# A change to a kernel

A Trainium2 kernel in raw Bass. Each change is traced through the code before it is run; then its result is given, and at the end why.

## The inputs

The reference program's inputs, by name, type and shape:

~~~text
L0_attn_x: float32 [4, 2048, 256]
L0_attn_c_attn_w: float32 [768, 256]
L0_attn_c_attn_b: float32 [768]
L0_attn_q2l_w: float32 [32, 16]
L0_attn_q2l_b: float32 [32]
L0_attn_kv2l_w: float32 [32, 16]
L0_attn_kv2l_b: float32 [32]
L0_attn_l2o_w: float32 [16, 32]
L0_attn_l2o_b: float32 [16]
L0_attn_wqk_w: float32 [32, 32]
L0_attn_wqk_b: float32 [32]
L0_attn_cproj_w: float32 [256, 256]
L0_attn_cproj_b: float32 [256]
L0_ffn_rw1: float32 [256, 1024]
L0_ffn_rb1: float32 [1024]
L0_ffn_rw2: float32 [1024, 8]
L0_ffn_rb2: float32 [8]
L0_ffn_ew1: float32 [8, 256, 1024]
L0_ffn_eb1: float32 [8, 1024]
L0_ffn_ew2: float32 [8, 1024, 256]
L0_ffn_eb2: float32 [8, 256]
~~~

## The kernel

This version passes the check below. Parts that the changes do not touch are left out, as marked.

~~~python
from contextlib import ExitStack
import numpy as np
import concourse.bass as bass
from concourse import mybir
F32 = mybir.dt.float32
F32R = mybir.dt.float32r
BF16 = mybir.dt.bfloat16
U32 = mybir.dt.uint32
ALU = mybir.AluOpType
ACT = mybir.ActivationFunctionType
AX = mybir.AxisListType
P = 128
B, T, C = 4, 2048, 256
N = B * T
H, HD, L = 16, 16, 32
HG = P // L
G = H // HG
CH = 512
NC = T // CH
TT = CH // P
KC = C // P
SLOTS = B * G
SCALE = float(L) ** -0.5
# ... lines 24 to 37 left out
def project_heads(nc, a, d):
    NU = NC * G
    LAG = 2
    OPS = 4
    with ExitStack() as ctx:
# ... lines 43 to 77 left out
        v_tok = sb("v_tok", [P, 2, TT, H, L])
# ... lines 79 to 125 left out
        def chunks(c, per, plus=0, bufs=1):
            return c[0] * (NC // bufs * per) + (c[1] // G // bufs * per + plus)
# ... lines 128 to 136 left out
        def has_chunk(c, ahead):
            return not isinstance(c[0], int) or c[1] // G + ahead < B * NC
        @block.gpsimd
        def _(pool):
            def load(chunk, buf):
                pool.dma_start(xt[:, buf], xt_src[chunk]).then_inc(xt_in[buf], 16)
            def low_x(c):
                buf = c[1] // G % 2
                more = has_chunk(c, 2)
                if more:
                    nxt = c[0] * NC + (c[1] // G + 2)
# ... lines 148 to 166 left out
        def _(sp):
# ... lines 168 to 184 left out
            for i in range(2):
                sp.wait_ge(parts_out[i], 16 * B * NU // 2 + FREE)
                sp.wait_ge(v_out[i], 16 * G * B * NC // 2 + FREE)
# ... lines 188 to 243 left out
        def _(act):
# ... lines 245 to 250 left out
            def finish(c):
                par = c[1] % 2
                act.wait_ge(fin_q_ready, units(c, 1, 1 + OPS))
                act.wait_ge(parts_out[par], units(c, 16, FREE, bufs=2))
                act.wait_ge(parts_done, units(c, 1, 1))
                nc.scalar.activation(q_full[:, par], fin_q[:], ACT.Identity, bias=b_qk[:], scale=SCALE)
                nc.scalar.activation(parts[:, par, 0], fin_q[:], ACT.Identity, bias=b_qk[:],
                                     scale=SCALE).then_inc(q_done, 1)
                act.wait_ge(k_full_done, units(c, 1, 1 + FREE))
                nc.scalar.activation(parts[:, par, 2], k_full[:, par], ACT.Copy).then_inc(k_high_done, 1)
# ... lines 261 to 277 left out
        def _(dve):
# ... lines 279 to 298 left out
            def rope(c):
                g, par = c[1] % G, c[1] % 2
                at = slice(c[1] // G % NC * CH, (c[1] // G % NC + 1) * CH)
                outs = ((0, b_q, cos, turned[:, par, 0]), (0, b_q, sin, turned[:, par, 1]),
                        (1, b_k, cos, k_cos[:, c[1] % OPS]), (1, b_k, sin, turned[:, par, 2]))
                for i, (x, bias, table, dst) in enumerate(outs):
# ... lines 305 to 308 left out
                    nc.vector.scalar_tensor_tensor(dst, lat[par][x][:], bias[:, g:g + 1], table[:, at],
                                                   ALU.add, ALU.mult).then_inc(roped, 1)
            def finish(c):
                par = c[1] % 2
                dve.wait_ge(fin_k_ready, units(c, 1, 1 + OPS))
                dve.wait_ge(k_high_done, units(c, 1, 1))
                nc.vector.tensor_tensor(k_full[:, par], fin_k[:], k_cos[:, c[1] % OPS], ALU.add).then_inc(k_full_done, 1)
            def low_parts(c):
                par = c[1] % 2
                dve.wait_ge(q_done, units(c, 1, 1 + FREE))
                nc.vector.tensor_tensor(parts[:, par, 1], q_full[:, par], parts[:, par, 0].bitcast(F32), ALU.subtract)
                dve.wait_ge(k_high_done, units(c, 1, 1 + 2))
                nc.vector.tensor_tensor(parts[:, par, 3], k_full[:, par], parts[:, par, 2].bitcast(F32),
# ... lines 322 to 346 left out
KS = [(s, c, kt) for s in range(SLOTS) for c in range(NC) for kt in range(TT * (c + 1))]
MU = [(s, c, j, t, kb) for s in range(SLOTS) for c in range(NC) for j in range(HG) for t in range(TT) for kb in range(c + 1)]
NK, NS, NU = len(KS), HG * len(KS), len(MU)
CHUNKS = SLOTS * NC
# ... lines 351 to 358 left out
def chunk_of(s, c):
    return s * NC + c
# ... lines 361 to 368 left out
FIRST_STEP = [KS.index((n // NC, n % NC, 0)) for n in range(CHUNKS)]
LAST_STEP = FIRST_STEP[1:] + [NK]
UNITS_THROUGH = [1 + max(u for u in range(NU) if chunk_of(*MU[u][:2]) == n) for n in range(CHUNKS)]
class Order:
    MODE, DRAIN = 0.112, 0.17
    def __init__(self):
        self.units_before_score = [0] * NS
# ... lines 376 to 383 left out
        self.reduced, self.exped, self.weighed = [0.0] * NU, [0.0] * NS, [0.0] * NK
        self.masked, self.read, self.divided = {}, {}, {}
        self.rows, self.parts_due = {}, []
        while self.h < NS or self.w < NK or self.turned < CHUNKS:
            self.step()
    def starts(self):
        free, tiled = self.now + self.MODE * self.tiled, self.now + self.MODE * (not self.tiled)
        at = {}
        u, h, w = self.u, self.h, self.w
        if u < NU and chunk_of(*MU[u][:2]) - chunk_of(*KS[min(h, NS - 1) // HG][:2]) <= QBUF - 2:
            at["unit"] = max(free, self.reduced[u - MAXB] if u >= MAXB else 0.0)
        if h < NS and h // HG - PROBS < w:
# ... lines 396 to 400 left out
        if w < NK and HG * (w + 1) <= h:
            s, c, kt = KS[w]
            n = chunk_of(s, c)
            if kt or n == 0 or n - 1 in self.divided:
                at["weigh"] = max(tiled, self.exped[HG * w + HG - 1], self.masked.get(w, 0.0),
# ... lines 406 to 410 left out
        at = self.starts()
# ... lines 412 to 457 left out
        wait = 0.13 if on_diagonal(u) and ready > self.vector else 0.0
# ... lines 459 to 470 left out
    def score(self, start):
# ... lines 472 to 480 left out
        if h % HG == HG - 1 and kt >= TT * c:
            self.pool = max(self.pool, self.exped[h] + 0.1) + 0.64
            self.masked[k] = self.pool + 0.05
# ... lines 484 to 493 left out
def attend(nc, a, d):
    ROWS = 2 * HG * TT
    PUT = 16 * 2 * P // L
    LOAD = 16 * 7
    with ExitStack() as ctx:
# ... lines 499 to 501 left out
        k_st = sb("k_st", [98, 2, NC, HG, CH], F32R)
        v_st = sb("v_st", [P, 2, NC, TT, HG * L])
# ... lines 504 to 507 left out
        partial_max = sb("partial_max", [P, 2, HG * TT, NC])
# ... lines 509 to 518 left out
        ones_set = sem("ones_set")
        loaded = [sem(f"loaded{c}") for c in range(NC)]
# ... lines 521 to 528 left out
        masked = sem("masked")
# ... lines 530 to 538 left out
        qk_src = d["qk"].rearrange("s c f (j p) n -> s c f p j n", p=L)
# ... lines 540 to 542 left out
        def _(sp):
            def load(n):
                g, c = divmod(n, NC)
                if g >= 2:
                    sp.wait_ge(weighted, LAST_STEP[chunk_of(g - 2, NC - 1)])
                    sp.wait_ge(unit_scored, UNITS_THROUGH[chunk_of(g - 1, NC - 2)] + 1)
                if n >= QBUF:
                    sp.wait_ge(weighted, LAST_STEP[n - QBUF])
                for dst, f in ((q_st[0:L, n % QBUF], 0), (q_st[L:2 * L, n % QBUF], 0), (q_st[2 * L:3 * L, n % QBUF], 1),
                               (k_st[0:L, g % 2, c], 2), (k_st[L:2 * L, g % 2, c], 3), (k_st[2 * L:3 * L, g % 2, c], 2)):
                    sp.dma_start(dst.bitcast(F32), qk_src[g, c, f]).then_inc(loaded[c], 16)
                sp.dma_start(v_st[:, g % 2, c], d["v"][g, c]).then_inc(loaded[c], 16)
            def put_shift(n):
                sp.wait_ge(rows_ready, n + 1)
                for part in range(2):
                    row = q_st[3 * L + part:3 * L + part + 1, n % QBUF].rearrange("w j (t n) -> w (j t) n", n=P)
                    for at in range(0, P, L):
                        rows = slice(at + part * HG * TT, at + (part + 1) * HG * TT)
                        sp.dma_start(row[:, :, at:at + L].bitcast(F32), max_rows[rows, n % 2]).then_inc(shift_in[n % 2], 16)
            def store_y(n):
                g, c = divmod(n, NC)
                b, col = g // G, g % G * (HG * HD)
                sp.wait_ge(y_done, n + 1)
                sp.dma_start(d["y"][b, c, :, :, col:col + HG * HD],
                             y[:, n % 2].rearrange("p t j e -> p t (j e)")).then_inc(y_out[n % 2], 16)
            load(0)
            sp.dma_start(edge[:], a["edge"]).then_inc(consts_in, 16)
            sp.dma_start(ident[:], a["ident"]).then_inc(consts_in, 16)
            for c in range(1, NC):
                load(c)
            put_next = store_next = 0
            load_next = NC
            for h in range(NS):
                while put_next < CHUNKS and ORDER.units_before_score[h] >= min(UNITS_THROUGH[put_next] + 2, NU):
                    put_shift(put_next)
                    put_next += 1
                while store_next < CHUNKS and ORDER.scores_before_turn[store_next] + STORE_AFTER <= h:
                    store_y(store_next)
                    store_next += 1
                g, c = divmod(load_next, NC)
                if load_next < CHUNKS and h == HG * FIRST_STEP[chunk_of(g - 1, 0)] + 12 + 24 * c:
                    load(load_next)
                    load_next += 1
            for n in range(put_next, CHUNKS):
                put_shift(n)
            for n in range(store_next, CHUNKS):
                store_y(n)
            for i in range(2):
                sp.wait_ge(y_out[i], 16 * CHUNKS // 2)
        @block.tensor
        def _(pe):
            def max_unit(u):
                g, c, j, t, kb = MU[u]
                n = chunk_of(g, c)
                if j == 0 and t == 0 and kb == 0:
                    pe.wait_ge(loaded[c], LOAD * (g + 1))
                if u >= MAXB:
                    pe.wait_ge(unit_reduced, u - MAXB + 1)
                width = CH if kb < c else (t + 1) * P
                nc.tensor.matmul(max_ps[u % MAXB][:, 0:width], q_st[0:3 * L, n % QBUF, j, t * P:(t + 1) * P],
                                 k_st[0:3 * L, g % 2, kb, j, 0:width], start=True, stop=True).then_inc(unit_scored, 1)
            def score(h):
                k, j = divmod(h, HG)
                g, c, kt = KS[k]
                n = chunk_of(g, c)
                if kt == 0 and j == 0:
                    pe.wait_ge(shift_in[n % 2], PUT * (n // 2 + 1))
                if h >= SCOREB:
                    pe.wait_ge(exped, h - SCOREB + 1)
                q0 = max(kt - TT * c, 0) * P
                nc.tensor.matmul(score_ps[h % SCOREB][:, q0:CH],
                                 k_st[:, g % 2, kt // TT, j, (kt % TT) * P:(kt % TT + 1) * P],
                                 q_st[:, n % QBUF, j, q0:CH], start=True, stop=True).then_inc(scored, 1)
            def weigh(k):
                g, c, kt = KS[k]
                n = chunk_of(g, c)
                pe.wait_ge(exped, HG * (k + 1))
                if kt >= TT * c:
                    pe.wait_ge(masked, n * TT + (kt - TT * c) + 1)
                if kt == 0 and n:
                    pe.wait_ge(y_done, n)
                q0 = max(kt - TT * c, 0) * P
                for j in range(HG):
                    last = nc.tensor.matmul(acc[j * L:(j + 1) * L, q0:CH],
                                            v_st[:, g % 2, kt // TT, kt % TT, j * L:(j + 1) * L],
                                            probs[:, k % PROBS, j, q0:CH], start=(kt == 0),
                                            stop=(kt == TT * (c + 1) - 1), skip_group_check=True)
                last.then_inc(weighted, 1)
            def turn_sums(n):
                pe.wait_ge(acc_read, n + 1)
                for t in range(TT):
# ... lines 634 to 640 stand in the diff
                    weigh_next = weighed < NK and ORDER.scores_before_weighing[weighed] == h
                    turn_next = (turned < CHUNKS and ORDER.scores_before_turn[turned] == h
                                 and ORDER.weighed_before_turn[turned] == weighed)
                    if turn_next:
                        units = ORDER.units_before_turn[turned]
                    elif weigh_next:
                        units = ORDER.units_before_weighing[weighed]
                    else:
                        units = ORDER.units_before_score[h] if h < NS else NU
                    for u in range(u, units):
                        max_unit(u)
                    u = units
                    if turn_next:
                        turn_sums(turned)
                        turned += 1
                    elif weigh_next:
                        weigh(weighed)
# ... lines 658 to 663 stand in the diff
        def _(act):
            def read_acc(n):
                act.wait_ge(weighted, LAST_STEP[n])
                if n >= 2:
                    act.wait_ge(y_done, n - 1)
                nc.scalar.activation(y_raw[:, n % 2], acc[:], ACT.Copy).then_inc(acc_read, 1)
            read_next = 0
            for k in range(NK):
                g, c, kt = KS[k]
                q0 = max(kt - TT * c, 0) * P
                if k >= PROBS:
                    act.wait_ge(weighted, k - PROBS + 1)
                for j in range(HG):
                    act.wait_ge(scored, HG * k + j + 1)
                    nc.scalar.activation(probs[:, k % PROBS, j, q0:CH], score_ps[(HG * k + j) % SCOREB][:, q0:CH],
                                         ACT.Exp).then_inc(exped, 1)
                    if read_next < CHUNKS and HG * k + j == read_after(read_next):
                        read_acc(read_next)
# ... lines 682 to 691 stand in the diff
                pool.wait_ge(exped, HG * (k + 1))
                pool.sem_inc(edge_due, 1)
                block_probs = probs[:, k % PROBS, :, q0:q0 + P]
                nc.gpsimd.affine_select(out=block_probs, in_=block_probs, pattern=[[0, HG], [1, P]], compare_op=ALU.is_ge,
                                        fill=zero, base=0, channel_multiplier=-1).then_inc(masked, 1)
        @block.vector
        def _(dve):
            dve.wait_ge(consts_in, 32)
            def reduce_unit(u):
                g, c, j, t, kb = MU[u]
                m = chunk_of(g, c)
                bank = max_ps[u % MAXB]
                best = partial_max[:, m % 2, j * TT + t, kb:kb + 1]
                dve.wait_ge(unit_scored, u + 1)
                if kb < c:
                    nc.vector.tensor_reduce(best, bank[:], AX.X, ALU.max).then_inc(unit_reduced, 1)
                else:
                    width = (t + 1) * P
                    dve.sem_inc(masked_max_due, 1)
                    nc.vector.tensor_tensor_reduce(
                        out=edge_sum[:, u % MAXB, 0:width], in0=bank[:, 0:width], in1=edge[:, CH - width:CH], scale=1.0, scalar=LEAST,
                        op0=ALU.add, op1=ALU.max, accum_out=best).then_inc(unit_reduced, 1)
            def combine_max(m):
                dve.wait_ge(unit_reduced, UNITS_THROUGH[m])
                nc.vector.tensor_reduce(neg_max[:, m % 2], partial_max[:, m % 2, :, 0:m % NC + 1],
                                        AX.X, ALU.max, negate=True).then_inc(max_combined, 1)
            def high_max(m):
                dve.wait_ge(max_combined, m + 1)
                nc.vector.tensor_copy(max_parts[:, m % 2, 0:HG * TT], neg_max[:, m % 2]).then_inc(max_split, 1)
            def low_max(m):
                dve.wait_ge(max_split, 2 * m + 1)
                nc.vector.tensor_tensor(max_parts[:, m % 2, HG * TT:ROWS], neg_max[:, m % 2],
                                        max_parts[:, m % 2, 0:HG * TT].bitcast(F32), ALU.subtract).then_inc(max_split, 1)
            def turn_max(m):
                dve.wait_ge(max_split, 2 * m + 2)
                if m >= 2:
                    dve.wait_ge(shift_in[m % 2], PUT * (m // 2))
                nc.vector.transpose(max_rows[:, m % 2], max_parts[:, m % 2].bitcast(F32)).then_inc(rows_ready, 1)
            def divide(n):
                dve.wait_ge(sums_turned, n + 1)
                turned = acc[:].rearrange("p (t j l) -> p t j l", t=TT, j=HG)
                nc.vector.reciprocal(recip[:, n % 2], turned[:, :, :, HD]).then_inc(recip_done, 1)
                dve.wait_ge(recip_done, n + 1)
                if n >= 2:
                    dve.wait_ge(y_out[n % 2], 16 * (n // 2))
                nc.vector.tensor_tensor(y[:, n % 2], turned[:, :, :, 0:HD],
                                        recip[:, n % 2].unsqueeze(3).broadcast_to([P, TT, HG, HD]), ALU.mult).then_inc(y_done, 1)
            divided = 0
            for u in range(NU + 4):
                if u < NU:
                    reduce_unit(u)
                for stage, later in ((high_max, 1), (low_max, 2), (turn_max, 3)):
                    if u + 1 - later in UNITS_THROUGH:
                        stage(UNITS_THROUGH.index(u + 1 - later))
                if u + 1 in UNITS_THROUGH:
                    combine_max(UNITS_THROUGH.index(u + 1))
                while divided < CHUNKS and ORDER.units_before_turn[divided] == u + 1 < NU:
                    divide(divided)
                    divided += 1
            for n in range(divided, CHUNKS):
                divide(n)
EPS = 1e-5
SUBS = 2
DROPPED = 65536
TAGS = 3
ROW = C + TAGS
ROW_ID, FIRST, GAP = C, C + 1, C + 2
def mix_and_route(nc, a, d, early):
    NCH = B * NC
    ROUND = 4
    BODIES = (NCH - 1) // ROUND
    with ExitStack() as ctx:
        s = Scope(nc, ctx, "mix")
        sb, ps, sem = s.sb, s.ps, s.sem
        l2o = sb("l2o", [P, 64])
        kv2l = sb("kv2l", [P, 64])
        kv2l_b = sb("kv2l_b", [P, 1])
        l2o_b = sb("l2o_b", [64, 1])
        cproj = sb("cproj", [64, G, C])
        cproj_b = sb("cproj_b", [P, C])
# ... lines 772 to 775 left out
        rw2 = sb("rw2", [P, MC, L])
# ... lines 777 to 780 left out
        before = sb("before", [P, P], BF16)
# ... lines 782 to 791 left out
        row_ids = sb("row_ids", [P, B * NC, TT])
# ... lines 793 to 814 left out
        seen = sb("seen", [P, E])
# ... lines 816 to 981 left out
        def _(pe):
# ... lines 983 to 1031 left out
            def second_layer(c):
                pe.wait_ge(hid_done, count(c, MC, MC + FREE))
                pe.wait_ge(l2_copied, count(c, 1, FREE))
                for m in range(MC):
                    j = m % HG
                    last = nc.tensor.matmul(l2_ps[j * L:(j + 1) * L, :], rw2[:, m, :], hid[:, m, :],
# ... lines 1038 to 1119 left out
        def _(dve):
            nc.vector.memset(rw2[:, :, E:L], 0.0).then_inc(set_up, 1)
# ... lines 1122 to 1488 left out
def normalize(nc, d, out):
    NCH = B * NC
# ... lines 1491 to 1563 left out
def const_arrays():
    f = np.float32
    inv = (f(1.0) / np.power(f(10000.0), np.arange(0, L, 2, dtype=f) / f(L))).astype(f)
# ... lines 1567 to 1574 left out
    return {
        "cos": cos, "sin": sin, "rot": rot, "ident": np.eye(P, dtype=f),
        "rev": np.tile(E - np.arange(E, dtype=f), (P, 1)),
        "row_ids": ((np.arange(B * NC)[None, :, None] * P + row[:, None, None]) * TT + np.arange(TT)).astype(f),
        "empty_ids": (N + row[:, None] * 8 + np.arange(8)).astype(f),
        "before": (row[:, None] < row[None, :]).astype(f),
        "fold8": ((row[:, None] % L) == np.arange(E)[None, :]).astype(f),
# ... lines 1582 to 1615 left out
def program(nc, a, out):
    def scratch(name, shape, dt=F32):
        return nc.dram_tensor(name, shape, dt, kind="Internal").ap()
    d = {
        "qk": scratch("qk_parts", (SLOTS, NC, 4, P, CH)),
        "v": scratch("v_tokens", (SLOTS, NC, P, TT, HG * L)),
        "y": scratch("y_heads", (B, NC, P, TT, C)),
# ... lines 1623 to 1646 left out
~~~

## The check

Each version is built for the chip and then run in the instruction-level simulator with its race detector on. The run must end, and the outputs must be finite and agree with the reference within bounds. A version can fail by a data race, a semaphore race, a deadlock, NaN or inf, wrong values, a read of memory that it has not written, or a refusal by the build. The simulator fills memory that was never written with NaN and refuses most reads of bytes that still belong to an earlier tile.

## Change 1, to the kernel above

~~~diff
--- before.py
+++ after.py
@@ -634,7 +634,6 @@
                     last = nc.tensor.transpose(acc[:, t * P:(t + 1) * P], y_raw[:, n % 2, t * P:(t + 1) * P], ident[:])
                 last.then_inc(sums_turned, 1)
             pe.wait_ge(consts_in, 32)
-            pe.wait_ge(ones_set, 1)
             u = weighed = turned = 0
             for h in range(NS + 1):
                 while True:
@@ -658,6 +657,8 @@
                         weighed += 1
                     else:
                         break
+                if h < NS and h in (0, HG * FIRST_STEP[NC]):
+                    pe.wait_ge(ones_set, 1 if h == 0 else 2)
                 if h < NS:
                     score(h)
         @block.scalar
@@ -682,10 +683,15 @@
                         read_next += 1
         @block.gpsimd
         def _(pool):
-            nc.gpsimd.memset(k_st[3 * L:3 * L + 2].bitcast(F32), 1.0).then_inc(ones_set, 1)
+            nc.gpsimd.memset(k_st[3 * L:3 * L + 2, 0].bitcast(F32), 1.0).then_inc(ones_set, 1)
+            pool.wait_ge(ones_set, 1)
             zero = pool.to_reg(0.0)
             for k in range(NK):
                 g, c, kt = KS[k]
+                if k == FIRST_STEP[1]:
+                    pool.wait_ge(masked, TT)
+                    nc.gpsimd.memset(k_st[3 * L:3 * L + 2, 1].bitcast(F32), 1.0).then_inc(ones_set, 1)
+                    pool.wait_ge(ones_set, 2)
                 if kt < TT * c:
                     continue
                 q0 = (kt - TT * c) * P
~~~

### Trace

1. The hunks, in order.
 - PE prologue: `pe.wait_ge(ones_set, 1)` is removed ahead of the whole loop.
 - PE loop: just before `score(h)`, a wait on `ones_set` for 1 at h = 0, and for 2 at h = `HG * FIRST_STEP[NC]`.
 - Pool: the memset of `k_st[3 * L:3 * L + 2]` (partitions 96 and 97) covers only slot 0, followed by a wait on `ones_set` 1. At k = `FIRST_STEP[1]`, Pool waits `masked` >= TT, sets slot 1 to ones, increments `ones_set`, and waits for 2.

2. Numbers. HG = 128/32 = 4, G = 4, SLOTS = 16, NC = 4, TT = 4. The chunks of one slot have 4, 8, 12 and 16 steps, so `FIRST_STEP[1]` = 4, `FIRST_STEP[NC]` = `FIRST_STEP[4]` = 40, and the second PE wait sits at h = 160. `FIRST_STEP` is indexed by chunk number, and chunk 4 is (g=1, c=0), the first that reads `k_st[:, 1]`.

3. Which PE reads came after the removed wait? `max_unit` reads `q_st[0:3 * L, ...]` and `k_st[0:3 * L, ...]`, partitions 0 to 95 only, so it never touches the ones. Its data is guarded by `pe.wait_ge(loaded[c], LOAD * (g + 1))`. `weigh` reads `v_st` and `probs`; `turn_sums` reads `y_raw` and `ident`, with `consts_in` 32 still waited. Only `score` reads all 98 partitions of `k_st`.

4. Can a score read unset ones?
 - h = 0: g = 0, slot 0. The PE waits `ones_set` >= 1 immediately before `score(0)`, and Pool's memset carries that increment itself, so it marks completion.
 - h = 1 to 159: still g = 0, slot 0, covered by the same wait.
 - h = 160: g = 1, slot 1, wait for 2 just before it. Max units issued ahead for g = 1 read rows 0 to 95 only.
 - h = 320 onward: g = 2 returns to slot 0. The loads write `k_st[0:L]`, `[L:2 * L]` and `[2 * L:3 * L]`, never rows 96 and 97, so the ones persist to the last slot, g = 15 in slot 1.

5. Does the second memset collide with something running? It writes rows 96 and 97 of slot 1. Scores up to h = 159 read slot 0, at other bytes of those partitions. SP's loads of slot 1 and the max units reading it use partitions 0 to 95. No overlap, and the first reader of those bytes is closed by the wait for 2.

6. Could two increments meet one wait? The question is whether the second increment could land before the PE's wait for 1. That increment follows `pool.wait_ge(masked, TT)`. Masks of chunk 0 (k = 0 to 3, all with kt >= 0) give exactly 4 increments; each waits `exped` up to 16, which needs `scored`, which needs `score(0)`, issued after the PE's wait for 1. The second increment is thus ordered behind that wait. Pool's own wait for 1 precedes it too. Value 2 is final, so the waits for 2 have one source. For `masked`, increment 5 comes from Pool after its wait for 4.

7. Deadlock? Pool at k = 4 needs its own four masks, hence `exped` 16, hence scores 0 to 15. The PE stops for `ones_set` 2 only at h = 160, far past them. Between them, `weigh(0)` to `weigh(3)` need `masked` 1 to 4, which Pool issues before the memset. Chunk 1's masks start at k = 8 and are merely delayed by the memset; nothing the memset needs comes from the PE after those. No cycle. The timing model `Order` fixes the PE's order when the kernel is built, and an unmodelled delay only lengthens waits.

8. Legality. `k_st[3 * L:3 * L + 2, 0].bitcast(F32)` is [2, 4, 4, 512], contiguous per partition, in SBUF, starting at partition 96 as the earlier memset did. The trailing `pool.wait_ge` lines leave each memset complete before later Pool work. The Trainium skill warns that consecutive Pool instructions are no barrier between Q7 cores, but the following `affine_select` touches `probs`, not `k_st`. No space changes.

9. Weighing: the riskiest new access is `score(160)` reading rows 96 and 97 of slot 1, closed by `pe.wait_ge(ones_set, 1 if h == 0 else 2)` against the second memset's increment. The early max units are closed by their `0:3 * L` slice. The forecast is a pass.

Verdict before the run: it passes the check (chance of passing: 94 in 100).

### Result

The version passed the check. It also gave the right result on a Trainium2 chip.

## Why change 1 passed

A near version failed with a data race:

~~~text
RaceCondition: Serialization hazard (Pool instruction with Q7 core 0 writing SBUF partitions 96-111 then Pool instruction with Q7 core 6 writing SBUF partitions 96-111): the earlier instruction is Pool instruction #231 and engine Pool is only synchronized with Pool instructions through #230 when the current instruction issues; two Q7 cores both reading, or both writing, the same 16 SBUF partitions at the same time can corrupt data and hang the Pool engine (seen on trn2 hardware). Make the Pool engine wait for the earlier instruction's completion before it issues the current one.
Earlier instruction:
[cut]
~~~

From that version to this one:

~~~diff
--- before.py
+++ after.py
@@ -684,9 +684,13 @@
         @block.gpsimd
         def _(pool):
-            for par in range(2):
-                nc.gpsimd.memset(k_st[3 * L:3 * L + 2, par].bitcast(F32), 1.0).then_inc(ones_set, 1)
+            nc.gpsimd.memset(k_st[3 * L:3 * L + 2, 0].bitcast(F32), 1.0).then_inc(ones_set, 1)
+            pool.wait_ge(ones_set, 1)
             zero = pool.to_reg(0.0)
             for k in range(NK):
                 g, c, kt = KS[k]
+                if k == FIRST_STEP[1]:
+                    pool.wait_ge(masked, TT)
+                    nc.gpsimd.memset(k_st[3 * L:3 * L + 2, 1].bitcast(F32), 1.0).then_inc(ones_set, 1)
+                    pool.wait_ge(ones_set, 2)
                 if kt < TT * c:
                     continue
~~~

The place most easily broken is Pool against itself. Each memset starts at partition 96, so its Q7 core 0 writes partitions 96 and 97; `affine_select` spans `probs` from partition 0, so its core 6 writes 96-111. The message gives the rule: two cores both writing the same 16 partitions at once are a hazard, so different bytes do not help. The Trainium skill adds that consecutive Pool instructions are no barrier between cores.

The near version issued both memsets with no Pool wait on `ones_set` after the second. The message says Pool was synchronized through #230 but not #231; #231 is likely the second memset. The first was covered indirectly: `pool.wait_ge(exped, HG * (k + 1))` implies `score(0)`, which waits `ones_set` 1. Nothing before the first mask implied 2.

Here `pool.wait_ge(masked, TT)` finishes the four earlier masks before the second memset, and `pool.wait_ge(ones_set, 2)` finishes that memset before the next mask, at k = 8. `pool.wait_ge(ones_set, 1)` makes the first memset's order explicit. In the original kernel a single memset was covered through `exped`, because PE waited `ones_set` 1 before any score.

The score side holds too: the wait for 2 stands right before h = 160.

The trace in hindsight. Steps 4 and 6 decided the PE side: the waits at h = 0 and h = 160, and the second increment ordered behind four masks. Step 8 found the deciding lines, "leave each memset complete before later Pool work", but then closed the core warning with "touches `probs`, not `k_st`", which cannot close it: the hazard goes by partitions per core, not bytes. Step 6 used `pool.wait_ge(masked, TT)` for increment order only and missed that it keeps the masks' core 6 off the memset's core 0. Step 5 looked for collisions by bytes only and left out the masks, and step 9 named `score(160)` as the riskiest access and passed over the Pool pair. The result settles the doubts about order and deadlock; step 7 leaned on `Order`, most of whose lines are left out.

To carry over. When a Pool instruction starting at a nonzero partition is added or split beside full-height Pool instructions, check that a completion wait separates each such pair in both directions, even where the tensors differ, because the cores are counted from the operand's start partition.
